# A change to a kernel

A Trainium2 kernel in raw Bass. Each change is traced through the code before it is run; then its result is given, and at the end why.

## The inputs

From the reference program:

~~~python
kernel_name = 'mk_vit_tower_d1_tok_img256_7a7a50'
~~~

The reference program's inputs, by name, type and shape:

~~~text
x: float32 [32, 3, 336, 336]
L0_tok_W: float32 [256, 768]
L0_tok_b: float32 [256]
L0_attn_Wqkv: float32 [256, 1536]
L0_attn_Wout: float32 [512, 256]
L0_attn_bout: float32 [256]
L0_ffn_W_fx: float32 [256, 512]
L0_ffn_b_fx: float32 [512]
L0_ffn_W_x: float32 [256, 512]
L0_ffn_b_x: float32 [512]
L0_ffn_W_slice: float32 [64, 64]
L0_ffn_b_slice: float32 [64]
L0_ffn_W_q: float32 [64, 64]
L0_ffn_W_k: float32 [64, 64]
L0_ffn_W_v: float32 [64, 64]
L0_ffn_W_out: float32 [512, 256]
L0_ffn_b_out: float32 [256]
L0_ffn_temperature: float32 [1, 8, 1, 1]
~~~

## The kernel

This version passes the check below. Parts that the changes do not touch are left out, as marked.

~~~python
import concourse.bass as bass
from concourse import mybir
from contextlib import ExitStack
BATCH, CHANNELS, SIDE, PATCH = 32, 3, 336, 16
GRID = SIDE // PATCH
TOKENS = GRID * GRID
E = 256
PATCH_K = CHANNELS * PATCH * PATCH
HEADS, DH, KNN = 8, 64, 32
SLICES = 64
INNER = HEADS * DH
P = 128
ROWS = 112
NT = 4
NP = ROWS * NT
LAST = TOKENS - (NT - 1) * ROWS
KT = PATCH_K // P
EC = E // P
PAIRS = HEADS // 2
MAXROWS = 2 * HEADS
# ... lines 21 to 30 left out
    def count(self, per, k):
        c = self.off * per + k
        return c if self.reg is None else self.reg * (2 * per) + c
    def index(self):
        return self.off if self.reg is None else self.reg * 2 + self.off
    def back(self, n):
        return Image(self.reg, self.off - n)
    def exists(self):
        return self.reg is not None or self.off >= 0
class Ring:
    def __init__(self, banks, full, free, slots):
        self.banks, self.full, self.free = banks, full, free
        self.place, self.per = {}, [0] * len(banks)
# ... lines 44 to 47 left out
    def bank(self, name):
        return self.banks[self.place[name][0]]
    def full_of(self, name):
        return self.full[self.place[name][0]]
    def free_of(self, name):
        return self.free[self.place[name][0]]
    def emptied(self, name, img):
        b, k = self.place[name]
        return self.free[b], img.count(self.per[b], k)
    def holds(self, name, img):
        b, k = self.place[name]
        return self.full[b], img.count(self.per[b], k + 1)
    def gone(self, name, img):
        b, k = self.place[name]
        return self.free[b], img.count(self.per[b], k + 1)
    def all_gone(self, names, img):
        last = {}
        for name in sorted(names, key=lambda x: self.place[x][1]):
            last[self.place[name][0]] = name
        return [self.gone(name, img) for name in last.values()]
class Steps:
    def __init__(self, per):
        self.per, self.img, self.k = per, None, 0
    def begin(self, img):
        assert self.k in (0, self.per), (self.k, self.per)
        self.img, self.k = img, 0
    def next(self):
        self.k += 1
        return self.img.count(self.per, self.k)
def build(nc, xt, wtok, btok, wqkv, wout, bout, wfx, bfx, wxT, bx, wslice, bslice, temp,
          wqT2, wkT2, wvT2, wout2, bout2, identf, identb, diag, pick, out):
    fp32, bf16, fp16 = mybir.dt.float32, mybir.dt.bfloat16, mybir.dt.float16
    ALU, ACT, AX = mybir.AluOpType, mybir.ActivationFunctionType, mybir.AxisListType.X
    ctx = ExitStack()
    with ctx:
        def sb(name, shape, dt=fp32):
            return ctx.enter_context(nc.sbuf_tensor(name, shape, dt))
        def sem(name):
            return ctx.enter_context(nc.semaphore(name))
        consts = []
        def const(name, dram, dt=fp32):
            t = sb(name, list(dram.shape), dt)
            consts.append((t[:], dram))
            return t
        wtok_s = const("wtok_s", wtok)
# ... lines 93 to 99 stand in the diff
        identf_s = const("identf_s", identf)
        identb_s = const("identb_s", identb, bf16)
        diag_s = const("diag_s", diag, bf16)
        pick_s = const("pick_s", pick, bf16)
        ones_s = sb("ones_s", [P, P])
        half_s = sb("half_s", [P, NT])
        eps_s = sb("eps_s", [P, NT])
# ... lines 107 to 113 stand in the diff
        h = [sb(f"h{b}", [P, NT, E]) for b in range(2)]
        bn1 = sb("bn1", [P, NT, 6])
        mv1 = sb("mv1", [P, NT, 2])
        ve1 = sb("ve1", [P, NT])
        rstd1 = sb("rstd1", [P, NT])
        z = sb("z", [P, NT, E])
# ... lines 120 to 126 left out
        mask = sb("mask", [P, NT, MAXROWS + NP], bf16)
        maskmax = sb("maskmax", [P, NT, NP], bf16)
        parts = {x: [sb(f"{x}_{y}", [P, PAIRS, NP], fp16) for y in "hl"] for x in "qk"}
        k_hl = sb("k_hl", [P, HEADS, NP], fp16)
        q_hl = sb("q_hl", [P, HEADS, NP], fp16)
# ... lines 132 to 134 left out
        junk = [sb(f"junk{b}", [P, NP], bf16) for b in range(3)]
        mx = sb("mx", [P, NT, HEADS])
# ... lines 137 to 141 left out
        rden = sb("rden", [P, 2, NP])
        oT = sb("oT", [P, PAIRS, NP])
# ... lines 144 to 149 left out
        z2T_h, z2T_l = [early[:, n * NP:(n + 1) * NP].bitcast(fp16).rearrange("p (c n) -> p c n", c=EC) for n in range(2)]
        fx = sb("fx", [P, NT, PAIRS, P + 1])
        logit, sw = [x[:, :].rearrange("p (t h g) -> p t h g", t=NT, h=HEADS) for x in heads]
        lmax = sb("lmax", [P, NT, HEADS])
        lsum = sb("lsum", [P, NT, HEADS])
        swT = oT
# ... lines 156 to 158 left out
        tokenT, tokenQ, attnT = [late[n][:, 0:PAIRS * P].rearrange("p (c k) -> p c k", c=PAIRS) for n in range(3)]
        tokenC = late[0][:, PAIRS * P:PAIRS * (P + SLICES)].rearrange("p (c k) -> p c k", c=PAIRS)
# ... lines 161 to 165 left out
        mix = scorebuf[:, 0:PAIRS * E].rearrange("p (c e) -> p c e", c=PAIRS)
        res = sb("res", [P, NT, E])
        wqk_f = heads[0][:, :].rearrange("p (c n) -> p c n", c=EC)
        wv_f, wfx_f = [heads[1][:, n * 1024:(n + 1) * 1024].rearrange("p (c n) -> p c n", c=EC) for n in range(2)]
        wxT_s = res[:, :, :]
# ... lines 171 to 180 stand in the diff
            return Ring(banks, [sem(f"{name}{b}_full") for b in range(n)],
                        [sem(f"{name}{b}_free") for b in range(n)], slots)
        T4, C4, H8 = range(NT), range(PAIRS), range(HEADS)
        front = ring("front", 2, [f"tok{t}" for t in T4] + ["zT0", "zT1", "x2"] + [f"gram{t}" for t in T4]
                     + [f"q{c}" for c in C4] + [f"k{c}" for c in C4] + [f"v{t}" for t in T4]
                     + [f"maskT{t}" for t in T4])
# ... lines 187 to 194 stand in the diff
        setup_vec = sem("setup_vec")
        setup_chain = sem("setup_chain")
        setup_pe = sem("setup_pe")
        setup_act = sem("setup_act")
        patches_in = sem("patches_in")
        q_stacked = sem("q_stacked")
        k_stacked = sem("k_stacked")
# ... lines 202 to 207 left out
        z2_ready = sem("z2_ready")
        zT_high = sem("zT_high")
        z2T_high = sem("z2T_high")
        qk_high = sem("qk_high")
        v_high = sem("v_high")
        h_biased = sem("h_biased")
        h2_biased = sem("h2_biased")
# ... lines 215 to 225 stand in the diff
        pool_root1_step = sem("pool_root1_step")
        pool_root2_step = sem("pool_root2_step")
        block = ctx.enter_context(nc.Block())
        def over_images(eng, back_and_front):
            back_and_front(None, Image(None, 0))
            back_and_front(Image(None, 0), Image(None, 1))
            with eng.Fori(0, BATCH // 2 - 1) as i:
# ... lines 233 to 238 stand in the diff
        def _(sp):
            def take_wait():
                sp.nop(nofuse=True)
# ... lines 242 to 248 left out
            def stack(x, done, F, high_over_low):
# ... lines 250 to 254 left out
                for part, src in enumerate(parts[x]):
                    for dst, first in high_over_low:
                        rows = lo if part == first else hi
                        sp.dma_start(dst[rows, 0:HEADS:2, :], src[lo, :, :]).then_inc(done, 16)
                        sp.dma_start(dst[rows, 1:HEADS:2, :], src[hi, :, :]).then_inc(done, 16)
            def store(B):
                for t in range(1, NT):
                    sp.wait_ge(*rest.gone(f"out{t}", B))
                    take_wait()
                n = B.index()
                sp.dma_start(out[n, 0:3 * ROWS, :].rearrange("(t p) e -> p t e", p=ROWS),
                             res[0:ROWS, 0:3, :]).then_inc(out_stored, 16)
                sp.dma_start(out[n, 3 * ROWS:TOKENS, :], res[0:LAST, 3, :]).then_inc(out_stored, 16)
# ... lines 268 to 278 stand in the diff
            mm = nc.tensor.matmul
            pe.wait_ge(consts_in, 16 * len(consts))
            pe.wait_ge(setup_vec, 2)
            for c in range(EC):
                for p in C4:
                    last = mm(scores.banks[c][:, p * P:(p + 1) * P], wxT_s[:, p, c * P:(c + 1) * P],
                              wslice_s, start=True, stop=True)
# ... lines 286 to 293 left out
            pe.wait_ge(setup_vec, 3)
            pe.wait_ge(setup_act, 1)
            def split_product(out_, lhs, rhs, first=True, last=True):
# ... lines 297 to 311 stand in the diff
                    bank = ring_.bank(name)
                    for t in T4:
                        last = nc.tensor.transpose(bank[:, t * ROWS:(t + 1) * ROWS],
                                                   src[0:ROWS, t, c * P:(c + 1) * P], identf_s[0:ROWS, 0:ROWS])
                    last.then_inc(ring_.full_of(name), 1)
            def ztr(F):
                pe.wait_ge(z_ready, F.count(1, 1))
# ... lines 319 to 337 left out
            def qk(F, which):
                base = {"q": 0, "k": INNER}[which]
                for p in C4:
                    pe.wait_ge(*front.emptied(f"{which}{p}", F))
                    bank = front.bank(f"{which}{p}")
                    cols = slice(base + p * P, base + (p + 1) * P)
                    for c in range(EC):
                        last = split_product(bank[:, 0:NP], (wqkv_h[:, c, cols], wqkv_l[:, c, cols]),
                                             (zT_h[:, c, :], zT_l[:, c, :]), first=(c == 0), last=(c == 1))
                    last.then_inc(front.full_of(f"{which}{p}"), 1)
            def vals(F, ts):
                for t in ts:
                    pe.wait_ge(*front.emptied(f"v{t}", F))
                    bank = front.bank(f"v{t}")
                    rows = slice(t * ROWS, (t + 1) * ROWS)
                    for c in range(EC):
                        last = split_product(bank[0:ROWS, :], (zT_h[:, c, rows], zT_l[:, c, rows]),
                                             (wqkv_h[:, c, 2 * INNER:], wqkv_l[:, c, 2 * INNER:]),
                                             first=(c == 0), last=(c == 1))
                    last.then_inc(front.full_of(f"v{t}"), 1)
            def mask_tr(F, ts):
                pe.wait_ge(mask_ready, F.count(1, 1))
                for mt in ts:
                    pe.wait_ge(*front.emptied(f"maskT{mt}", F))
                    bank = front.bank(f"maskT{mt}").bitcast(bf16)
                    for t in T4:
                        last = nc.tensor.transpose(bank[:, t * ROWS:(t + 1) * ROWS],
# ... lines 365 to 379 stand in the diff
                bank = rest.bank("maxT").bitcast(bf16)
                for t in T4:
                    last = nc.tensor.transpose(bank[0:MAXROWS, t * ROWS:(t + 1) * ROWS],
                                               maxhl[0:ROWS, t, :], identb_s[0:ROWS, 0:ROWS])
                last.then_inc(rest.full_of("maxT"), 1)
# ... lines 385 to 397 left out
            def pv(B, hd):
# ... lines 399 to 416 left out
            def rows_product(B, names, srcT, w, n):
                chunks = srcT.shape[1]
                for t in T4:
                    pe.wait_ge(*rest.emptied(names[t], B))
                    bank = rest.bank(names[t])
                    for c in range(chunks):
                        last = mm(bank[0:ROWS, 0:n], srcT[:, c, t * ROWS:(t + 1) * ROWS], w[:, c, :],
# ... lines 424 to 445 stand in the diff
                for c in C4:
                    pe.wait_ge(*rest.emptied(f"swT{c}", B))
                    bank = rest.bank(f"swT{c}")
# ... lines 449 to 451 left out
                    last.then_inc(rest.full_of(f"swT{c}"), 1)
# ... lines 453 to 465 left out
            def square_tr(B, src, name):
                pe.wait_ge(*rest.emptied(name, B))
                bank = rest.bank(name)
                for p in C4:
                    last = nc.tensor.transpose(bank[:, p * P:(p + 1) * P], src[:, p, :], identf_s[:])
                last.then_inc(rest.full_of(name), 1)
            def token_tr(B):
                for sem_, n in rest.all_gone(["token0", "token1"], B):
# ... lines 474 to 484 stand in the diff
                for p in C4:
                    last = mm(bank[:, p * SLICES:(p + 1) * SLICES], tokenQ[:, p, :], tokenC[:, p, :],
                              start=True, stop=True)
                last.then_inc(rest.full_of("s2"), 1)
            def paired(B, names, lhs, rhs):
                for g in range(2):
                    pe.wait_ge(*rest.emptied(names[g], B))
                    bank = rest.bank(names[g])
                    for j in range(2):
                        p = 2 * g + j
# ... lines 495 to 504 stand in the diff
                    score_cols(B, 1)
                    pv(B, 0)
                if F is not None:
                    ztr(F)
                if B is not None:
                    score_cols(B, 2)
                    pv(B, 1)
                if F is not None:
                    gram(F)
                if B is not None:
                    for hd in range(3, HEADS):
# ... lines 516 to 554 stand in the diff
            over_images(pe, body)
        @block.scalar
        def _(act):
            A = nc.scalar.activation
# ... lines 559 to 562 left out
            def copy(ring_, name, img, dst, width=None, src=None):
                act.wait_ge(*ring_.holds(name, img))
                bank = ring_.bank(name)
                A(dst, bank[:, 0:width] if src is None else src(bank), ACT.Copy).then_inc(ring_.free_of(name), 1)
# ... lines 567 to 577 left out
            def qk(F, which):
                for p in C4:
                    act.wait_ge(*front.holds(f"{which}{p}", F))
                    A(parts[which][0][:, p, :], front.bank(f"{which}{p}")[:, 0:NP], ACT.Copy).then_inc(qk_high, 1)
            def vals(F, ts):
                for t in ts:
                    act.wait_ge(*front.holds(f"v{t}", F))
                    bank = front.bank(f"v{t}")[0:ROWS, :].rearrange("p (c j d) -> p c j d", c=PAIRS, j=2)
                    A(v1[0:ROWS, t, :, 0, 0:DH], bank[:, :, 0, :], ACT.Copy)
                    A(v1[0:ROWS, t, :, 1, DH:P], bank[:, :, 1, :], ACT.Copy).then_inc(v_high, 1)
            def masks(F):
                for t in T4:
                    copy(front, f"maskT{t}", F, maskmax[:, t, :], src=lambda bank: bank.bitcast(bf16)[:, 0:NP])
            def maxima(B):
                act.wait_ge(*rest.holds("maxT", B))
                bank = rest.bank("maxT").bitcast(bf16)
                for t in T4:
                    last = A(maskmax[0:MAXROWS, t, :], bank[0:MAXROWS, 0:NP], ACT.Copy)
                last.then_inc(rest.free_of("maxT"), 1)
            def exps(B, hd):
                for t in T4:
                    act.wait_ge(*scores.holds(f"sT{hd}_{t}", B))
                    bank = scores.bank(f"sT{hd}_{t}")[0:ROWS, 0:NP]
# ... lines 601 to 606 stand in the diff
                    exps(B, 0)
                    exps(B, 1)
                if F is not None:
# ... lines 610 to 656 stand in the diff
            over_images(act, body)
        @block.vector
        def _(dve):
# ... lines 660 to 670 stand in the diff
            V.memset(v1[:], 1.0)
            V.memset(fx[:, :, :, P:P + 1], 1.0)
            V.memset(token[:], 0.0)
            V.memset(attn[:], 0.0).then_inc(setup_vec, 1)
            dve.wait_ge(consts_in, 16 * len(consts))
            V.tensor_scalar(temp_s[:], temp_s[:], 0.1, 5.0, ALU.max, ALU.min).then_inc(setup_chain, 1)
# ... lines 677 to 681 left out
            low_part(wqkv_l[:, :, 2 * INNER:], wv_f, wqkv_h[:, :, 2 * INNER:])
            low_part(wfx_l[:], wfx_f, wfx_h[:])
            dve.wait_ge(setup_chain, 2)
            invt = temp_s[:, :].unsqueeze(2).to_broadcast([P, HEADS, SLICES])
            dve.wait_ge(setup_pe, 1)
# ... lines 687 to 703 stand in the diff
                    last = V.bn_stats(bn[0:ROWS, t, :], src[0:ROWS, t, :])
                last.then_inc(step_sem, 1)
                dve.wait_ge(step_sem, steps.next())
                take_wait()
# ... lines 708 to 710 left out
                dve.wait_ge(rstd_sem, img.count(1, 1))
                for t in T4:
                    last = V.tensor_scalar(dst[0:ROWS, t, :], src[0:ROWS, t, :], mv[0:ROWS, t, 0:1],
                                           rstd[0:ROWS, t:t + 1], ALU.subtract, ALU.mult)
                last.then_inc(dst_sem, 1)
            def tok(F):
                front_step.begin(F)
                for t in T4:
                    dve.wait_ge(*front.holds(f"tok{t}", F))
                    V.tensor_tensor(h[par(F)][0:ROWS, t, :], front.bank(f"tok{t}")[0:ROWS, 0:E],
                                    btok_s[0:ROWS, :], ALU.add).then_inc(front.free_of(f"tok{t}"), 1)
                for sem_, n in front.all_gone([f"tok{t}" for t in T4], F):
                    dve.wait_ge(sem_, n)
                layernorm(front_step, vec_front_step, F, h[par(F)], bn1, mv1, z, var1_ready, rstd1, rstd1_ready,
                          z_ready)
            def low_transposed(ring_, name, high_sem, low, high, img):
                for c in range(EC):
                    dve.wait_ge(high_sem, img.count(EC, c + 1))
                    low_part(low[:, c, :], ring_.bank(f"{name}{c}")[:, 0:NP], high[:, c, :])\
                        .then_inc(ring_.free_of(f"{name}{c}"), 1)
# ... lines 731 to 737 left out
            def neighbours(F, t):
# ... lines 739 to 751 left out
            def low_qk(F, which):
                for p in C4:
                    dve.wait_ge(qk_high, F.count(2 * PAIRS, "qk".index(which) * PAIRS + p + 1))
                    low_part(parts[which][1][:, p, :], front.bank(f"{which}{p}")[:, 0:NP],
                             parts[which][0][:, p, :]).then_inc(front.free_of(f"{which}{p}"), 1)
            def low_vals(F, ts):
                for t in ts:
                    dve.wait_ge(v_high, F.count(NT, t + 1))
                    bank = front.bank(f"v{t}")[0:ROWS, :].rearrange("p (c j d) -> p c j d", c=PAIRS, j=2)
                    low = v_l[0:ROWS, t, :, :].rearrange("p (c j) d -> p c j d", j=2)
# ... lines 762 to 779 stand in the diff
                    .then_inc(vec_back_step, 1)
                dve.wait_ge(vec_back_step, back_step.next())
# ... lines 782 to 796 stand in the diff
                    dve.wait_ge(*rest.holds(f"proj{t}", B))
                    V.tensor_tensor(h2[0:ROWS, t, :], rest.bank(f"proj{t}")[0:ROWS, 0:E], h[par(B)][0:ROWS, t, :],
                                    ALU.add).then_inc(rest.free_of(f"proj{t}"), 1)
                for sem_, n in rest.all_gone([f"proj{t}" for t in T4], B):
                    dve.wait_ge(sem_, n)
# ... lines 802 to 824 stand in the diff
                    dve.wait_ge(logit_exped, B.count(NT, t + 1))
                    V.tensor_reduce(lsum[0:ROWS, t, :], st, AX, ALU.add).then_inc(vec_back_step, 1)
                    dve.wait_ge(vec_back_step, back_step.next())
                    V.reciprocal(lsum[0:ROWS, t, :], lsum[0:ROWS, t, :]).then_inc(vec_back_step, 1)
                    dve.wait_ge(vec_back_step, back_step.next())
                    V.tensor_tensor(st, st, wide(lsum, t), ALU.mult).then_inc(sw_ready, 1)
# ... lines 831 to 862 left out
            def outputs(B):
                dve.wait_ge(h2_biased, B.count(1, 1))
                if B.back(1).exists():
                    dve.wait_ge(out_stored, B.back(1).count(32, 32))
                for t in T4:
                    dve.wait_ge(*rest.holds(f"out{t}", B))
                    V.tensor_tensor(res[0:ROWS, t, :], rest.bank(f"out{t}")[0:ROWS, 0:E], h2[0:ROWS, t, :],
# ... lines 870 to 921 stand in the diff
        def _(pool):
            G = nc.gpsimd
            root1_step = Steps(1)
            root2_step = Steps(1)
            pool.wait_ge(setup_vec, 1)
# ... lines 927 to 980 left out
    for hd in range(HEADS):
# ... lines 982 to 995 left out
        "bslice": rows(np.tile(a["L0_ffn_b_slice"], HEADS)),
# ... lines 997 to 1015 left out
~~~

## The check

Each version is built for the chip and then run in the instruction-level simulator with its race detector on. The run must end, and the outputs must be finite and agree with the reference within bounds. A version can fail by a data race, a semaphore race, a deadlock, NaN or inf, wrong values, a read of memory that it has not written, or a refusal by the build. The simulator fills memory that was never written with NaN and refuses most reads of bytes that still belong to an earlier tile.

## Change 1, to the kernel above

~~~diff
--- before.py
+++ after.py
@@ -93,7 +93,6 @@
         btok_s = const("btok_s", btok)
         wout_s = const("wout_s", wout)
         bout_s = const("bout_s", bout)
-        bfx_s = const("bfx_s", bfx)
         bx_s = const("bx_s", bx)
         temp_s = const("temp_s", temp)
         bout2_s = const("bout2_s", bout2)
@@ -107,7 +106,8 @@
         wqkv_h, wqkv_l = sb("wqkv_h", [P, EC, 3 * INNER], fp16), sb("wqkv_l", [P, EC, 3 * INNER], fp16)
         wfx_h, wfx_l = sb("wfx_h", [P, EC, INNER], fp16), sb("wfx_l", [P, EC, INNER], fp16)
         wlog_h, wlog_l = sb("wlog_h", [P, EC, INNER], fp16), sb("wlog_l", [P, EC, INNER], fp16)
-        blog_s = sb("blog_s", [P, INNER])
+        bfx_rows, blog_rows = sb("bfx_rows", [P, INNER], fp16), sb("blog_rows", [P, INNER], fp16)
+        ones_h = sb("ones_h", [P, ROWS], fp16)
         wqk_s = sb("wqk_s", [P, P])
         wvo_s = sb("wvo_s", [P, PAIRS, E])
         patches = sb("patches", [P, KT, NP])
@@ -171,10 +171,11 @@
         bslice_s = z[:, 0:2, :].rearrange("p a b -> p (a b)")
         bxrep = early[:, 0:PAIRS * P].rearrange("p (c k) -> p c k", c=PAIRS)
         wout2_s = h[0][:, :, :]
+        bfx_s, blog_s = [rden[:, :, :].rearrange("p a b -> p (a b)")[:, 0:INNER], oT[:, 0:2, :].rearrange("p a b -> p (a b)")[:, 0:INNER]]
         wslice_s, wqT2_s, wkT2_s, wvT2_s = [scorebuf[:, n * P:(n + 1) * P] for n in range(4)]
         wlog_f = h[1][:, :, :].rearrange("p a b -> p (a b)").rearrange("p (c n) -> p c n", c=EC)
         consts += [(wqk_f, wqkv[:, :, 0:2 * INNER]), (wv_f, wqkv[:, :, 2 * INNER:]), (wfx_f, wfx), (wxT_s, wxT),
-                   (bslice_s, bslice), (wout2_s, wout2), (wslice_s, wslice), (wqT2_s, wqT2), (wkT2_s, wkT2),
+                   (bslice_s, bslice), (bfx_s, bfx), (wout2_s, wout2), (wslice_s, wslice), (wqT2_s, wqT2), (wkT2_s, wkT2),
                    (wvT2_s, wvT2)]
         def ring(name, n, slots):
             banks = [ctx.enter_context(nc.psum_tensor(f"{name}{b}", [P, 512], fp32)) for b in range(n)]
@@ -187,8 +188,8 @@
         scores = ring("scores", 3, [f"s{t}_{hd}" for t in T4 for hd in H8]
                       + [f"sT{hd}_{t}" for hd in H8 for t in T4])
         rest = ring("rest", 3, ["maxT"] + [f"pv{hd}" for hd in H8]
-                    + [f"proj{t}" for t in T4] + ["z2T0", "z2T1"] + [f"fx{t}" for t in T4]
-                    + [f"logit{t}" for t in T4] + [f"swT{c}" for c in C4] + ["token0", "token1", "tokenT",
+                    + [f"proj{t}" for t in T4] + ["z2T0", "z2T1"] + [f"logit{t}" for t in T4]
+                    + [f"fx{t}" for t in T4] + [f"swT{c}" for c in C4] + ["token0", "token1", "tokenT",
                     "tokenQ", "s2", "u0", "u1", "attnT", "mix0", "mix1"]
                     + [f"out{t}" for t in T4])
         consts_in = sem("consts_in")
@@ -215,11 +216,13 @@
         mask_ready = sem("mask_ready")
         maxhl_ready = sem("maxhl_ready")
         probs_split = sem("probs_split")
+        sums_ready = sem("sums_ready")
+        pair_normed = sem("pair_normed")
         probs_ready = sem("probs_ready")
-        logit_shifted = sem("logit_shifted")
         logit_exped = sem("logit_exped")
         sw_ready = sem("sw_ready")
         attn_exped = sem("attn_exped")
+        tokenT_whole = sem("tokenT_whole")
         attn_ready = sem("attn_ready")
         vec_front_step = sem("vec_front_step")
         vec_back_step = sem("vec_back_step")
@@ -233,6 +236,8 @@
                 back_and_front(Image(i, 1), Image(i, 2))
                 back_and_front(Image(i, 2), Image(i, 3))
             back_and_front(Image(None, BATCH - 1), None)
+        EARLY = 16
+        TAIL = [range(n, min(n + 3, EARLY)) for n in range(0, 18, 3)]
         def par(img):
             return img.off % 2
         @block.sync
@@ -268,11 +273,13 @@
             def body(B, F):
                 if F is not None:
                     load(F)
+                if B is not None and B.back(1).exists():
+                    store(B.back(1))
+                if F is not None:
                     stack("q", q_stacked, F, [(q_hl, 0), (q_lh, 1)])
                     stack("k", k_stacked, F, [(k_hl, 0)])
-                if B is not None:
-                    store(B)
             over_images(sp, body)
+            store(Image(None, BATCH - 1))
             sp.wait_ge(out_stored, 32 * BATCH)
         @block.tensor
         def _(pe):
@@ -297,15 +304,16 @@
                 mm(out_, lhs[0], rhs[0], start=first, stop=False)
                 mm(out_, lhs[0], rhs[1], start=False, stop=False)
                 return mm(out_, lhs[1], rhs[0], start=False, stop=last)
-            def tok(F):
-                pe.wait_ge(patches_in, F.count(16, 16))
-                for t in T4:
-                    pe.wait_ge(*front.emptied(f"tok{t}", F))
-                    bank = front.bank(f"tok{t}")
-                    for k in range(KT):
-                        last = mm(bank[0:ROWS, 0:E], patches[:, k, t * ROWS:(t + 1) * ROWS],
-                                  wtok_s[:, k, :], start=(k == 0), stop=(k == KT - 1))
-                    last.then_inc(front.full_of(f"tok{t}"), 1)
+            def tok(F, steps):
+                for t, k in [divmod(n, KT) for n in steps]:
+                    if (t, k) == (0, 0):
+                        pe.wait_ge(patches_in, F.count(16, 16))
+                    if k == 0:
+                        pe.wait_ge(*front.emptied(f"tok{t}", F))
+                    last = mm(front.bank(f"tok{t}")[0:ROWS, 0:E], patches[:, k, t * ROWS:(t + 1) * ROWS],
+                              wtok_s[:, k, :], start=(k == 0), stop=(k == KT - 1))
+                    if k == KT - 1:
+                        last.then_inc(front.full_of(f"tok{t}"), 1)
             def transposes(ring_, names, img, src):
                 for c, name in enumerate(names):
                     pe.wait_ge(*ring_.emptied(name, img))
@@ -365,15 +373,15 @@
                                                    mask[0:ROWS, t, mt * ROWS:mt * ROWS + P],
                                                    identb_s[0:ROWS, 0:ROWS])
                     last.then_inc(front.full_of(f"maskT{mt}"), 1)
-            def score_rows(B):
-                pe.wait_ge(q_stacked, B.count(128, 128))
-                pe.wait_ge(k_stacked, B.count(64, 64))
-                for t in T4:
-                    for hd in H8:
-                        pe.wait_ge(*scores.emptied(f"s{t}_{hd}", B))
-                        bank = scores.bank(f"s{t}_{hd}")
-                        mm(bank[0:ROWS, 0:NP], q_hl[:, hd, t * ROWS:(t + 1) * ROWS], k_hl[:, hd, :],
-                           start=True, stop=True).then_inc(scores.full_of(f"s{t}_{hd}"), 1)
+            def score_rows(B, tiles):
+                for t, hd in [divmod(n, HEADS) for n in tiles]:
+                    if (t, hd) == (0, 0):
+                        pe.wait_ge(q_stacked, B.count(128, 128))
+                        pe.wait_ge(k_stacked, B.count(64, 64))
+                    pe.wait_ge(*scores.emptied(f"s{t}_{hd}", B))
+                    bank = scores.bank(f"s{t}_{hd}")
+                    mm(bank[0:ROWS, 0:NP], q_hl[:, hd, t * ROWS:(t + 1) * ROWS], k_hl[:, hd, :],
+                       start=True, stop=True).then_inc(scores.full_of(f"s{t}_{hd}"), 1)
             def max_tr(B):
                 pe.wait_ge(maxhl_ready, B.count(1, 1))
                 pe.wait_ge(*rest.emptied("maxT", B))
@@ -424,22 +432,23 @@
                                   start=(c == 0), stop=(c == chunks - 1))
                     last.then_inc(rest.full_of(names[t]), 1)
             def proj(B):
-                for sem_, n in rest.all_gone([f"pv{hd}" for hd in H8], B):
-                    pe.wait_ge(sem_, n)
+                pe.wait_ge(pair_normed, B.count(PAIRS, PAIRS))
                 rows_product(B, [f"proj{t}" for t in T4], oT, wout_s, E)
             def ffn_transpose(B):
                 pe.wait_ge(z2_ready, B.count(1, 1))
                 transposes(rest, ["z2T0", "z2T1"], B, z2)
-            def ffn_in(B, which, w_h, w_l):
-                for sem_, n in rest.all_gone(["z2T0", "z2T1"], B):
-                    pe.wait_ge(sem_, n)
+            def ffn_in(B, which, w_h, w_l, bias_rows):
+                if which == "logit":
+                    for sem_, n in rest.all_gone(["z2T0", "z2T1"], B):
+                        pe.wait_ge(sem_, n)
                 for t in T4:
                     pe.wait_ge(*rest.emptied(f"{which}{t}", B))
                     bank = rest.bank(f"{which}{t}")
                     rows = slice(t * ROWS, (t + 1) * ROWS)
                     for c in range(EC):
-                        last = split_product(bank[0:ROWS, :], (z2T_h[:, c, rows], z2T_l[:, c, rows]),
-                                             (w_h[:, c, :], w_l[:, c, :]), first=(c == 0), last=(c == 1))
+                        split_product(bank[0:ROWS, :], (z2T_h[:, c, rows], z2T_l[:, c, rows]),
+                                      (w_h[:, c, :], w_l[:, c, :]), first=(c == 0), last=False)
+                    last = mm(bank[0:ROWS, :], ones_h[:], bias_rows[:], start=False, stop=True)
                     last.then_inc(rest.full_of(f"{which}{t}"), 1)
             def sw_tr(B):
                 pe.wait_ge(sw_ready, B.count(NT, NT))
@@ -474,11 +483,12 @@
                     pe.wait_ge(sem_, n)
                 square_tr(B, token, "tokenT")
             def token_q(B):
-                pe.wait_ge(*rest.gone("tokenT", B))
+                pe.wait_ge(tokenT_whole, B.count(1, 1))
                 pe.wait_ge(*rest.emptied("tokenQ", B))
                 mm(rest.bank("tokenQ")[:, :], wqk_s[:], tokenT[:, :, :], start=True, stop=True)\
                     .then_inc(rest.full_of("tokenQ"), 1)
             def token_scores(B):
+                pe.wait_ge(*rest.gone("tokenT", B))
                 pe.wait_ge(*rest.gone("tokenQ", B))
                 pe.wait_ge(*rest.emptied("s2", B))
                 bank = rest.bank("s2")
@@ -495,10 +505,15 @@
                         last = mm(bank[:, j * E:(j + 1) * E], lhs[:, p, :], rhs[:, p, :], start=True, stop=True)
                     last.then_inc(rest.full_of(names[g]), 1)
             def body(B, F):
-                if B is not None:
-                    score_rows(B)
-                if F is not None:
-                    tok(F)
+                if B is not None and F is not None:
+                    for n in range(EARLY, NT * HEADS):
+                        score_rows(B, [n])
+                        tok(F, range(n - EARLY, n - EARLY + 1))
+                    tok(F, range(NT * HEADS - EARLY, NT * KT))
+                elif F is not None:
+                    tok(F, range(NT * KT))
+                else:
+                    score_rows(B, range(EARLY, NT * HEADS))
                 if B is not None:
                     max_tr(B)
                     score_cols(B, 0)
@@ -516,39 +531,52 @@
                         score_cols(B, hd)
                         pv(B, hd - 1)
                     pv(B, HEADS - 1)
+                if F is not None:
+                    qk(F, "q")
+                if B is not None:
                     proj(B)
                 if F is not None:
-                    qk(F, "q")
+                    qk(F, "k")
                 if B is not None:
                     ffn_transpose(B)
-                    ffn_in(B, "fx", wfx_h, wfx_l)
-                    ffn_in(B, "logit", wlog_h, wlog_l)
-                if F is not None:
-                    qk(F, "k")
+                if F is not None:
+                    vals(F, [0, 1])
+                if B is not None:
+                    ffn_in(B, "logit", wlog_h, wlog_l, blog_rows)
+                    ffn_in(B, "fx", wfx_h, wfx_l, bfx_rows)
+                if F is not None:
+                    vals(F, [2, 3])
+                    mask_tr(F, T4)
                 if B is not None:
                     sw_tr(B)
                     tokens(B)
                 if F is not None:
-                    vals(F, [0, 1])
+                    score_rows(F, TAIL[0])
                 if B is not None:
                     token_tr(B)
                 if F is not None:
-                    vals(F, [2])
+                    score_rows(F, TAIL[1])
                 if B is not None:
                     token_q(B)
                 if F is not None:
-                    vals(F, [3])
+                    score_rows(F, TAIL[2])
                 if B is not None:
                     token_scores(B)
                     paired(B, ["u0", "u1"], tokenT, wvo_s)
                 if F is not None:
-                    mask_tr(F, T4)
+                    score_rows(F, TAIL[3])
                 if B is not None:
                     pe.wait_ge(attn_ready, B.count(1, 1))
                     square_tr(B, attn, "attnT")
+                if F is not None:
+                    score_rows(F, TAIL[4])
+                if B is not None:
                     for sem_, n in rest.all_gone(["attnT", "u0", "u1"], B):
                         pe.wait_ge(sem_, n)
                     paired(B, ["mix0", "mix1"], attnT, u)
+                if F is not None:
+                    score_rows(F, TAIL[5])
+                if B is not None:
                     for sem_, n in rest.all_gone(["attnT", "mix0", "mix1"], B):
                         pe.wait_ge(sem_, n)
                     rows_product(B, [f"out{t}" for t in T4], swT, mix, E)
@@ -601,6 +629,16 @@
                     A(probs[hd % 2][0:ROWS, t, :], bank, ACT.Exp, scale=SCALE).then_inc(probs_split, 1)
                     A(probs_h[hd % 2][0:ROWS, t, :], bank, ACT.Exp, scale=SCALE)\
                         .then_inc(scores.free_of(f"sT{hd}_{t}"), 1)
+            def outputs_and_sums(B, hd):
+                own, other = slice((hd % 2) * DH, (hd % 2 + 1) * DH), slice((1 - hd % 2) * DH, (2 - hd % 2) * DH)
+                p = hd // 2
+                if hd % 2 == 0 and p >= 2:
+                    act.wait_ge(pair_normed, B.count(PAIRS, p - 1))
+                act.wait_ge(*rest.holds(f"pv{hd}", B))
+                bank = rest.bank(f"pv{hd}")
+                A(oT[own, p, :], bank[own, 0:NP], ACT.Copy)
+                last = A(rden[own, p % 2, :], bank[other, 0:NP], ACT.Copy)
+                last.then_inc(rest.free_of(f"pv{hd}"), 1)
             def body(B, F):
                 if B is not None:
                     maxima(B)
@@ -610,47 +648,46 @@
                     front_transposed(F)
                 if B is not None:
                     exps(B, 2)
+                    outputs_and_sums(B, 0)
                 if F is not None:
                     norms(F)
                 if B is not None:
                     for hd in range(3, HEADS):
                         exps(B, hd)
+                        outputs_and_sums(B, hd - 2)
+                    outputs_and_sums(B, HEADS - 2)
+                    outputs_and_sums(B, HEADS - 1)
                 if F is not None:
                     qk(F, "q")
+                    qk(F, "k")
                 if B is not None:
                     for c in range(EC):
                         act.wait_ge(*rest.holds(f"z2T{c}", B))
                         A(z2T_h[:, c, :], rest.bank(f"z2T{c}")[:, 0:NP], ACT.Copy).then_inc(z2T_high, 1)
                 if F is not None:
-                    qk(F, "k")
+                    vals(F, [0, 1])
                 if B is not None:
                     for t in T4:
-                        act.wait_ge(logit_shifted, B.count(NT, t + 1))
+                        act.wait_ge(*rest.gone(f"logit{t}", B))
                         A(sw[0:ROWS, t, :, :], logit[0:ROWS, t, :, :], ACT.Exp).then_inc(logit_exped, 1)
+                        copy(rest, f"fx{t}", B, fx[0:ROWS, t, :, 0:P],
+                             src=lambda bank: bank[0:ROWS, :].rearrange("p (c k) -> p c k", c=PAIRS))
+                if F is not None:
+                    vals(F, [2, 3])
+                    masks(F)
+                if B is not None:
                     for c in C4:
                         copy(rest, f"swT{c}", B, swT[:, c, :], NP)
-                if F is not None:
-                    vals(F, [0, 1])
-                if B is not None:
                     act.wait_ge(*rest.holds("tokenT", B))
                     bank = rest.bank("tokenT")[:, :].rearrange("p (c k) -> p c k", c=PAIRS)
+                    A(tokenT[:, :, :], bank, ACT.Copy).then_inc(tokenT_whole, 1)
                     A(tokenC[0:DH, :, :], bank[0:DH, :, 0:SLICES], ACT.Copy)
-                    A(tokenC[DH:P, :, :], bank[DH:P, :, SLICES:P], ACT.Copy)
-                    A(tokenT[:, :, :], bank, ACT.Copy).then_inc(rest.free_of("tokenT"), 1)
-                if F is not None:
-                    vals(F, [2])
-                if B is not None:
+                    A(tokenC[DH:P, :, :], bank[DH:P, :, SLICES:P], ACT.Copy).then_inc(rest.free_of("tokenT"), 1)
                     copy(rest, "tokenQ", B, tokenQ[:, :, :], 512)
-                if F is not None:
-                    vals(F, [3])
-                if B is not None:
                     act.wait_ge(*rest.gone("s2", B))
                     A(aexp[:, :, :], ash[:, :, :], ACT.Exp, scale=SCALE).then_inc(attn_exped, 1)
                     for g in range(2):
                         copy(rest, f"u{g}", B, u[:, 2 * g:2 * g + 2, :], 512)
-                if F is not None:
-                    masks(F)
-                if B is not None:
                     copy(rest, "attnT", B, attnT[:, :, :], 512)
                     for g in range(2):
                         copy(rest, f"mix{g}", B, mix[:, 2 * g:2 * g + 2, :], 512)
@@ -660,11 +697,14 @@
             V = nc.vector
             def take_wait():
                 dve.nop(nofuse=True)
-            back_step = Steps(1 + HEADS + 1 + 3 * NT + 4 + 3)
+            back_step = Steps(1 + PAIRS + 1 + 3 * NT + 4 + 3)
             front_step = Steps(1 + 8 * NT)
             def low_part(dst, x, high):
                 return V.tensor_tensor(dst, x, high, ALU.subtract)
             V.memset(ones_s[:], 1.0)
+            V.memset(ones_h[:], 1.0)
+            V.memset(bfx_rows[:], 0.0)
+            V.memset(blog_rows[:], 0.0)
             V.memset(half_s[:], -0.5)
             V.memset(eps_s[:], EPS)
             V.memset(mask[:, :, 0:MAXROWS], 0.0)
@@ -687,17 +727,22 @@
             V.tensor_copy(wqk_s[:], front.banks[0][:, 0:P])
             for g in range(2):
                 V.tensor_copy(wvo_s[:, 2 * g:2 * g + 2, :], rest.banks[g][:, :].rearrange("p (c e) -> p c e", c=2))
-            V.tensor_tensor(blog_s[:], scores.banks[2][:, :], bslice_s, ALU.add)
+            V.tensor_tensor(blog_s, scores.banks[2][:, :], bslice_s, ALU.add)
+            V.tensor_copy(bfx_rows[0:1, :], bfx_s[0:1, :])
             for c in range(EC):
                 last = V.tensor_tensor(wlog_f[:, c, :].rearrange("p (h g) -> p h g", h=HEADS),
                                        scores.banks[c][:, :].rearrange("p (h g) -> p h g", h=HEADS), invt, ALU.mult)
             last.then_inc(setup_chain, 1)
             dve.wait_ge(setup_chain, 3)
             V.tensor_copy(wlog_h[:], wlog_f).then_inc(setup_chain, 1)
-            V.tensor_tensor(blog_s[:, :].rearrange("p (h g) -> p h g", h=HEADS),
-                            blog_s[:, :].rearrange("p (h g) -> p h g", h=HEADS), invt, ALU.mult)
-            dve.wait_ge(setup_chain, 4)
-            low_part(wlog_l[:], wlog_f, wlog_h[:]).then_inc(setup_vec, 1)
+            V.tensor_tensor(blog_s.rearrange("p (h g) -> p h g", h=HEADS),
+                            blog_s.rearrange("p (h g) -> p h g", h=HEADS), invt, ALU.mult).then_inc(setup_chain, 1)
+            dve.wait_ge(setup_chain, 5)
+            V.tensor_copy(blog_rows[0:1, :], blog_s[0:1, :]).then_inc(setup_chain, 1)
+            low_part(wlog_l[:], wlog_f, wlog_h[:])
+            low_part(bfx_rows[32:33, :], bfx_s[0:1, :], bfx_rows[0:1, :])
+            dve.wait_ge(setup_chain, 6)
+            low_part(blog_rows[32:33, :], blog_s[0:1, :], blog_rows[0:1, :]).then_inc(setup_vec, 1)
             dve.wait_ge(setup_vec, 3)
             def layernorm(steps, step_sem, img, src, bn, mv, dst, var_sem, rstd, rstd_sem, dst_sem):
                 for t in T4:
@@ -762,18 +807,19 @@
                     low_part(low[:, :, 0, :], bank[:, :, 0, :], v1[0:ROWS, t, :, 0, 0:DH])
                     low_part(low[:, :, 1, :], bank[:, :, 1, :], v1[0:ROWS, t, :, 1, DH:P])\
                         .then_inc(front.free_of(f"v{t}"), 1)
-            def maxima(B):
+            def row_maxima(B, tiles):
+                for t, hd in [divmod(n, HEADS) for n in tiles]:
+                    name = f"s{t}_{hd}"
+                    if (t, hd) == (0, 0):
+                        dve.wait_ge(mask_ready, B.count(1, 1))
+                    dve.wait_ge(*scores.holds(name, B))
+                    take_wait()
+                    V.tensor_tensor_reduce(
+                        out=junk[scores.place[name][0]][0:ROWS, :], in0=scores.bank(name)[0:ROWS, 0:NP],
+                        in1=mask[0:ROWS, t, MAXROWS:], scale=1.0, scalar=-3e38, op0=ALU.add, op1=ALU.max,
+                        accum_out=mx[0:ROWS, t, hd:hd + 1]).then_inc(scores.free_of(name), 1)
+            def maxima_parts(B):
                 back_step.begin(B)
-                dve.wait_ge(mask_ready, B.count(1, 1))
-                for t in T4:
-                    for hd in H8:
-                        name = f"s{t}_{hd}"
-                        dve.wait_ge(*scores.holds(name, B))
-                        take_wait()
-                        V.tensor_tensor_reduce(
-                            out=junk[scores.place[name][0]][0:ROWS, :], in0=scores.bank(name)[0:ROWS, 0:NP],
-                            in1=mask[0:ROWS, t, MAXROWS:], scale=1.0, scalar=-3e38, op0=ALU.add, op1=ALU.max,
-                            accum_out=mx[0:ROWS, t, hd:hd + 1]).then_inc(scores.free_of(name), 1)
                 for sem_, n in scores.all_gone([f"s{NT - 1}_{hd}" for hd in H8], B):
                     dve.wait_ge(sem_, n)
                 V.tensor_scalar(maxhl[0:ROWS, :, 0:HEADS], mx[0:ROWS, :, :], -1.0, None, ALU.mult)\
@@ -782,15 +828,12 @@
                 V.scalar_tensor_tensor(out=maxhl[0:ROWS, :, HEADS:MAXROWS], in0=mx[0:ROWS, :, :], scalar=-1.0,
                                        in1=maxhl[0:ROWS, :, 0:HEADS], op0=ALU.mult, op1=ALU.subtract)\
                  .then_inc(maxhl_ready, 1)
-            def norm(B, hd):
-                own, other = slice((hd % 2) * DH, (hd % 2 + 1) * DH), slice((1 - hd % 2) * DH, (2 - hd % 2) * DH)
-                dve.wait_ge(*rest.holds(f"pv{hd}", B))
-                bank = rest.bank(f"pv{hd}")
-                r_ = rden[own, (hd // 2) % 2, :]
-                V.reciprocal(r_, bank[other, 0:NP]).then_inc(vec_back_step, 1)
+            def norm(B, p):
+                dve.wait_ge(*rest.gone(f"pv{2 * p}", B))
+                dve.wait_ge(*rest.gone(f"pv{2 * p + 1}", B))
+                V.reciprocal(rden[:, p % 2, :], rden[:, p % 2, :]).then_inc(vec_back_step, 1)
                 dve.wait_ge(vec_back_step, back_step.next())
-                V.tensor_tensor(oT[own, hd // 2, :], bank[own, 0:NP], r_, ALU.mult)\
-                    .then_inc(rest.free_of(f"pv{hd}"), 1)
+                V.tensor_tensor(oT[:, p, :], oT[:, p, :], rden[:, p % 2, :], ALU.mult).then_inc(pair_normed, 1)
             def proj(B):
                 dve.wait_ge(h_biased, B.count(1, 1))
                 for t in T4:
@@ -802,23 +845,13 @@
                 layernorm(back_step, vec_back_step, B, h2, bn2, mv2, z2, var2_ready, rstd2, rstd2_ready, z2_ready)
             def wide(x, t):
                 return x[0:ROWS, t, :].unsqueeze(2).to_broadcast([ROWS, HEADS, SLICES])
-            def ffn_in(B):
-                for t in T4:
-                    dve.wait_ge(*rest.holds(f"fx{t}", B))
-                    V.tensor_tensor(fx[0:ROWS, t, :, 0:P],
-                                    rest.bank(f"fx{t}")[0:ROWS, :].rearrange("p (c k) -> p c k", c=PAIRS),
-                                    bfx_s[0:ROWS, :].rearrange("p (c k) -> p c k", c=PAIRS),
-                                    ALU.add).then_inc(rest.free_of(f"fx{t}"), 1)
-                for t in T4:
-                    lt = logit[0:ROWS, t, :, :]
+            def ffn_shift(B):
+                for t in T4:
                     dve.wait_ge(*rest.holds(f"logit{t}", B))
-                    V.tensor_tensor(lt, rest.bank(f"logit{t}")[0:ROWS, :].rearrange("p (h g) -> p h g", h=HEADS),
-                                    blog_s[0:ROWS, :].rearrange("p (h g) -> p h g", h=HEADS),
-                                    ALU.add).then_inc(rest.free_of(f"logit{t}"), 1)
-                    dve.wait_ge(*rest.gone(f"logit{t}", B))
-                    V.tensor_reduce(lmax[0:ROWS, t, :], lt, AX, ALU.max).then_inc(vec_back_step, 1)
+                    bank = rest.bank(f"logit{t}")[0:ROWS, :].rearrange("p (h g) -> p h g", h=HEADS)
+                    V.tensor_reduce(lmax[0:ROWS, t, :], bank, AX, ALU.max).then_inc(vec_back_step, 1)
                     dve.wait_ge(vec_back_step, back_step.next())
-                    V.tensor_tensor(lt, lt, wide(lmax, t), ALU.subtract).then_inc(logit_shifted, 1)
+                    V.tensor_tensor(logit[0:ROWS, t, :, :], bank, wide(lmax, t), ALU.subtract)                        .then_inc(rest.free_of(f"logit{t}"), 1)
             def ffn_softmax(B):
                 for t in T4:
                     st = sw[0:ROWS, t, :, :]
@@ -870,52 +903,56 @@
                                     ALU.add).then_inc(rest.free_of(f"out{t}"), 1)
             def body(B, F):
                 if B is not None:
-                    maxima(B)
+                    row_maxima(B, range(EARLY, NT * HEADS))
+                    maxima_parts(B)
                 if F is not None:
                     tok(F)
-                if B is not None:
-                    norm(B, 0)
-                if F is not None:
                     low_transposed(front, "zT", zT_high, zT_l, zT_h, F)
-                if B is not None:
-                    norm(B, 1)
-                if F is not None:
                     gram(F)
                     neighbours(F, 0)
                 if B is not None:
+                    norm(B, 0)
+                if F is not None:
+                    neighbours(F, 1)
+                if B is not None:
+                    norm(B, 1)
+                if F is not None:
+                    neighbours(F, 2)
+                if B is not None:
                     norm(B, 2)
-                if F is not None:
-                    neighbours(F, 1)
-                if B is not None:
                     norm(B, 3)
                 if F is not None:
-                    neighbours(F, 2)
-                if B is not None:
-                    norm(B, 4)
+                    low_qk(F, "q")
+                if B is not None:
+                    proj(B)
+                if F is not None:
+                    low_qk(F, "k")
+                if B is not None:
+                    low_transposed(rest, "z2T", z2T_high, z2T_l, z2T_h, B)
+                if F is not None:
+                    low_vals(F, [0, 1])
+                if B is not None:
+                    ffn_shift(B)
+                    ffn_softmax(B)
                 if F is not None:
                     neighbours(F, 3)
-                if B is not None:
-                    norm(B, 5)
-                    norm(B, 6)
-                    norm(B, 7)
-                    proj(B)
-                if F is not None:
-                    low_qk(F, "q")
-                if B is not None:
-                    low_transposed(rest, "z2T", z2T_high, z2T_l, z2T_h, B)
-                    ffn_in(B)
-                if F is not None:
-                    low_qk(F, "k")
-                if B is not None:
-                    ffn_softmax(B)
+                    low_vals(F, [2, 3])
+                if B is not None:
                     tokens(B)
                 if F is not None:
-                    low_vals(F, [0, 1])
-                    low_vals(F, [2])
-                    low_vals(F, [3])
+                    row_maxima(F, TAIL[0])
+                    row_maxima(F, TAIL[1])
+                    row_maxima(F, TAIL[2])
                 if B is not None:
                     token_shift(B)
+                if F is not None:
+                    row_maxima(F, TAIL[3])
+                if B is not None:
                     token_attn(B)
+                if F is not None:
+                    row_maxima(F, TAIL[4])
+                    row_maxima(F, TAIL[5])
+                if B is not None:
                     outputs(B)
             over_images(dve, body)
         @block.gpsimd
~~~

### Trace

1. The diff, hunk by hunk.
- Constants: `bfx_s` leaves SBUF of its own and becomes a view of `rden`. `blog_s` becomes a view of `oT`. New fp16 tensors are `bfx_rows`, `blog_rows` [128, 512] and `ones_h` [128, 112].
- `consts +=`: adds `(bfx_s, bfx)`.
- Ring `rest`: the logit slots now precede the fx slots.
- Semaphores: adds `sums_ready`, `pair_normed`, `tokenT_whole`; drops `logit_shifted`.
- `EARLY = 16`, `TAIL`: six ranges over score tiles 0..15.
- SP: `store` runs one image late, with a last one after the loop.
- PE: `tok` takes steps and `score_rows` takes tiles; `proj` waits `pair_normed`; `ffn_in` adds a bias matmul; `token_q` waits `tokenT_whole`; the body interleaves score tiles 16..31 of B with tok steps of F and puts F's tiles 0..15 at the tail.
- ACT: `outputs_and_sums` empties the pv banks; fx is copied here; body reordered.
- DVE: setup of the bias rows; `maxima` split into `row_maxima` and `maxima_parts`; `norm` per pair; `ffn_shift`; body reordered.

2. Bias setup: is every byte written before the matmul reads it? The memsets zero all 128 partitions of both row tensors. Row 0 receives the high part and row 32 the low part, so `ones_h` times `bias_rows` adds high plus low. `ones_h` is fp16, as are the rows, and the matmul has 112 stationary columns and 512 moving columns, one bank. The output row 32 is a quadrant start; the two inputs of each `low_part` both start at partition 0. This is legal.

3. Are the same-engine reads in setup ordered? `setup_chain` counts temperature 1, an unseen step 2, `wlog_f` 3, `wlog_h` 4, scaled `blog_s` 5, `blog_rows[0:1]` 6. The scaling of `blog_s` stands behind `dve.wait_ge(setup_chain, 3)`, after the add that wrote it. The copy stands behind 5, and the subtraction behind 6. `setup_vec` reaches 3 on the last of them, and PE waits `setup_vec, 3`.

4. Do the aliases hold? `rden` has 2·448 = 896 fp32 columns per partition and `oT[:, 0:2, :]` also 896; 512 fit. They are next written by ACT in `outputs_and_sums`, behind `rest.holds`, hence behind PE products issued after `setup_vec, 3`. No overlap in time.

5. Ring order. In `rest` PE issues maxT, pv, proj, z2T, logit, fx, swT, which is the new slot order. In `scores` it issues s16..s31 of B, then sT of B, then s0..s15 of F through `TAIL` (0-2, 3-5, 6-8, 9-11, 12-14, 15). That again matches the slot list. In `front` it issues tok, zT, gram, q, k, v, maskT in list order.

6. First body, `(None, Image 0)`. PE takes the `elif F is not None` arm: `tok(F, range(NT * KT))`. KT = 768 // 128 = 6, so 24 steps. DVE has no B work ahead of its `tok(F)`, so it drains each tok bank as it fills; tok2 may wait on tok0 and gets it. The tail then leaves score tiles 0..15 of image 0 reduced by `row_maxima`. The lines that decide when the gram banks are freed are left out, so the move of `neighbours(F, 3)` cannot be judged.

7. Second body, `(Image 0, Image 1)`: the interleave. PE runs `for n in range(EARLY, NT * HEADS)`: `score_rows(B, [n])`, then `tok(F, range(n - EARLY, n - EARLY + 1))`. The first trips:
- n = 16: score tile 16 (t 2, hd 0), tok step 0 = (0, 0), waits for `patches_in` and the bank of tok0.
- n = 21: tile 21, step 5 = (0, 5), which increments the full semaphore of tok0.
- n = 22: tile 22, step 6 = (1, 0), waits for the bank of tok1.
- n = 27: tile 27, step 11 = (1, 5), tok1 full.
- n = 28: tile 28 (t 3, hd 4), step 12 = (2, 0).

8. What does n = 28 wait for? At k == 0 the code runs `pe.wait_ge(*front.emptied(f"tok{t}", F))` with t = 2. `ring("front", 2, ...)` gives two PSUM banks. The placement lines are left out, but tok0, tok1 and tok2 are three tiles on two banks, and `emptied` returns the free count for the k slots before it on that bank. Under the rotation the names suggest, tok2 is bank 0, slot k = 1, so the wait needs tok0 of image 1 freed. If placement differed, some third tok would still share a bank with an earlier one, at n = 28 or before.

9. Who frees tok0 of image 1? Only DVE `tok(F)`: `.then_inc(front.free_of(f"tok{t}"), 1)`. ACT has no tok consumer in the printed part. In the DVE body the order is `row_maxima(B, range(EARLY, NT * HEADS))`, `maxima_parts(B)`, then `tok(F)`. The row maxima cover tiles 16..31, each behind `dve.wait_ge(*scores.holds(name, B))`.

10. Could DVE reach `tok(F)` with PE halted at n = 28? DVE reduces tiles 16..28, which PE has issued. Its next wait is the full count for tile 29 (s3_5). PE increments that only in `score_rows(B, [29])`, which is trip n = 29, after the tok step at which it stands. Each engine's instruction stream is its own and a wait holds what follows; the Trainium skill's overview says the engines synchronize only through semaphores. PE waits for DVE's tok0, DVE waits for PE's tile 29. Neither can move.

11. Could the count be met already, from image 0? `Image.count(per, k)` adds `off * per`, so image 1's wait for slot 1 asks for every release of image 0 on that bank plus one. Image 0 supplies exactly `per` of them. The last one is missing. The earlier program avoided this cycle because all 32 score tiles were issued before the first tok wait.

12. Remaining places. `sums_ready` is declared and never used, harmless. `tokenT_whole` is raised by ACT's first copy, and `token_scores` still waits `rest.gone("tokenT", B)` for the other two. `pair_normed` counts 1..4 per image; ACT's wait `p - 1` for p = 2, 3 guards reuse of `rden[:, p % 2, :]`. `norm` waits both `gone` counts before reading a pair. The `store` order ends with image 31 and `32 * BATCH`, consistent with two DMAs of 16 per image. None of these precedes the stop in step 10.

13. Weighing: the setup and first body show no fault in printed lines. In the second body PE at n = 28 and DVE at tile 29 wait on each other on every schedule, independent of timing, because two front banks hold only tok0 and tok1. The forecast is a deadlock.

Verdict before the run: it deadlocks (chance of passing: 3 in 100).

### Result

The version deadlocked.

~~~text
DeadlockException: Deadlock detected!
simulate(): machine quiescent with 56 timeline(s) still parked — deadlock:
  core 0 I-3845: parked on SemWait { wait: SyncWait { sync_type: semaphore, id: 110, ant_name: Some("rest0_full"), wait_mode: sem_ge_imm, wait_value: Some(1), wait_reg: None }, receive_overhead_ns: 8 }
  core 0 I-5218: parked on SemWait { wait: SyncWait { sync_type: semaphore, id: 106, ant_name: Some("scores2_full"), wait_mode: sem_ge_imm, wait_value: Some(10), wait_reg: None }, receive_overhead_ns: 11 }
[cut]
~~~

## Trying a fix

Steps 7 to 10 found it. `scores2_full` at 10 is the DVE waiting for tile 29; `rest0_full` at 1 is ACT waiting for maxT of image 0; the rest is cut. Only tok0 and tok1, 2 * KT steps, may precede the last score tile.

~~~diff
--- before.py
+++ after.py
@@ -509,6 +509,6 @@
                     for n in range(EARLY, NT * HEADS):
                         score_rows(B, [n])
-                        tok(F, range(n - EARLY, n - EARLY + 1))
-                    tok(F, range(NT * HEADS - EARLY, NT * KT))
+                        tok(F, range(n - EARLY, min(n - EARLY + 1, 2 * KT)))
+                    tok(F, range(2 * KT, NT * KT))
                 elif F is not None:
                     tok(F, range(NT * KT))
~~~

Trips 16 to 27 issue steps 0 to 11, later trips issue an empty range, and steps 12 to 23 follow tile 31. The DVE can then finish its row maxima and free tok0. Every step still runs once, in ring order. The printed body orders show no other cycle. The remaining risk is a race or a missing wait in the new tail, resting on left-out lines and hidden until now by the early stop. Chance of passing: 80 in 100.

The patched version passed the check.

The pass confirms that holding tok2 and tok3 back until tile 31 is issued removes the cycle; the patched version was not run on a chip. The patch cures the fault by PE order. It gives up the tok steps among tiles 28 to 31; the DVE order was another place to mend. Giving `scores2_full` at 10 to tile 29 rests on rotation, a guess at left-out Ring lines. PE's own wait is not in the printed part of the message; that it stood at tok2 follows from the code and from the patch, which moves only the steps from tok2 on. No hunk is proven alone.

## Why change 1 failed

The rule comes from the code: a ring slot is emptied only where its consumer stands in that consumer's own order. A producer may run ahead by as many tiles as the ring has banks, and front has two. The overview page adds that engines synchronize only through semaphores. Before the change, PE issued every score tile of an image ahead of the first tok wait, in the order in which DVE takes them. By that rule a chip would hang too (not run).

The trace in hindsight. The forecast was right. Steps 8 to 10 decided it, and they hold. The result settles the bank placement that step 8 left open only in part: the count of 10 fits rotation for scores, while for front three tiles on two banks force a shared bank whatever the placement. Step 3 counted an unseen `setup_chain` 2, and step 6 left the gram banks open; the failing run got past both for image 0, since DVE had finished setup and the first body when it stopped at tile 29, and the patched version keeps that order.

To carry over. When one engine's loop is interleaved with work for a second ring, check trip by trip that the engines emptying the two rings take the tiles in a compatible order, since once every bank of a ring is filled the next tile waits for a release that may stand behind the other loop.
